# A change to a kernel

A Trainium2 kernel in raw Bass. Each change is traced through the code before it is run; then its result is given, and at the end why.

## The inputs

From the reference program:

~~~python
kernel_name = 'mk_adj_preln_d1_adj_r2_39692c'
_drawn_inputs = setup_inputs
def setup_inputs(seed: int=0):
    np.random.seed(seed)
    _w = jnp.asarray
    def _rec_inputs():
        import jax
        import jax.numpy as jnp
        _gk = jax.random.key(seed)
        x = -0.001547 + 1.001 * jax.random.normal(jax.random.fold_in(_gk, 1), (64, 128, 128), jnp.float32)
        _w = (1.0 + jnp.arange(128, dtype=jnp.float32)) ** (-0.5)
        _w = _w / _w.mean()
        _pij = jnp.clip(0.125 * _w[:, None] * _w[None, :], 0.0, 1.0)
        _a = jax.random.uniform(jax.random.fold_in(_gk, 2), (64, 128, 128)) < _pij
        _a = jnp.logical_or(_a, jnp.swapaxes(_a, -1, -2))
        _a = jnp.logical_or(_a, jnp.eye(128, dtype=bool))
        _af = _a.astype(jnp.float32)
        _af = _af * jax.random.uniform(jax.random.fold_in(_gk, 3), (64, 128, 128), jnp.float32, 0.05, 4.99997)
        adj = _af
        return (x, adj)
    x, adj = _rec_inputs()
    def _L0_gnn_setup():
        import jax, jax.numpy as jnp
        import numpy as np
        B, N, NAB, NF, NG = (8, 128, 128, 128, 64)
        CUTOFF = 5.0
        LN2 = float(np.log(2.0))
        def ssp(x):
            return jax.nn.softplus(x) - LN2
        key = jax.random.key(seed)
        ks = jax.random.split(key, 12)
        r = jax.random.normal(ks[0], (B, N, NAB), dtype=jnp.float32)
        e = jax.random.uniform(ks[1], (B, N, N), dtype=jnp.float32) * CUTOFF
        A = (jax.random.uniform(ks[2], (B, N, N)) < 0.3).astype(jnp.float32)
        s = 0.05
        W1 = jax.random.normal(ks[3], (NF, NG), dtype=jnp.float32) * s
        b1 = jnp.zeros((NF,), jnp.float32)
        W2 = jax.random.normal(ks[4], (NF, NF), dtype=jnp.float32) * s
        b2 = jnp.zeros((NF,), jnp.float32)
        Wa = jax.random.normal(ks[5], (NF, NAB), dtype=jnp.float32) * s
        Wd1 = jax.random.normal(ks[6], (NAB, NF), dtype=jnp.float32) * s
        bd1 = jnp.zeros((NAB,), jnp.float32)
        Wd2 = jax.random.normal(ks[7], (NAB, NAB), dtype=jnp.float32) * s
        bd2 = jnp.zeros((NAB,), jnp.float32)
        return {'r': r, 'e': e, 'A': A, 'W1': W1, 'b1': b1, 'W2': W2, 'b2': b2, 'Wa': Wa, 'Wd1': Wd1, 'bd1': bd1, 'Wd2': Wd2, 'bd2': bd2}
    _L0_gnn_all = _L0_gnn_setup()
    _L0_gnn_in = {k: v for k, v in _L0_gnn_all.items() if k in ('W1', 'b1', 'W2', 'b2', 'Wa', 'Wd1', 'bd1', 'Wd2', 'bd2')}
    del _L0_gnn_all
    return {'x': x, 'adj': adj, 'L0_gnn_W1': _L0_gnn_in['W1'], 'L0_gnn_b1': _L0_gnn_in['b1'], 'L0_gnn_W2': _L0_gnn_in['W2'], 'L0_gnn_b2': _L0_gnn_in['b2'], 'L0_gnn_Wa': _L0_gnn_in['Wa'], 'L0_gnn_Wd1': _L0_gnn_in['Wd1'], 'L0_gnn_bd1': _L0_gnn_in['bd1'], 'L0_gnn_Wd2': _L0_gnn_in['Wd2'], 'L0_gnn_bd2': _L0_gnn_in['bd2']}
def setup_inputs(seed=0):
    import zlib
    import numpy as np
    out = dict(_drawn_inputs(seed))
    spreads = {'L0_gnn_b1': (0.0, 0.1),
     'L0_gnn_b2': (0.0, 0.1),
     'L0_gnn_bd1': (0.0, 0.346),
     'L0_gnn_bd2': (0.0, 0.1)}
    factors = {}
    for name, (base, spread) in spreads.items():
        noise = np.random.default_rng([zlib.crc32(name.encode()), seed]).standard_normal(out[name].shape)
        drawn = base * np.exp(spread * noise) if base else spread * noise
        out[name] = jnp.asarray(drawn.astype(out[name].dtype))
    for name, factor in factors.items():
        out[name] = (out[name] * factor).astype(out[name].dtype)
    return out
~~~

## The kernel

This version passes the check below. Lines that stand in the diff are not repeated here, as marked.

~~~python
import numpy as np
import concourse.bass as bass
from concourse import mybir
from contextlib import ExitStack
B, N, F, M = 64, 128, 128, 64
P = 128
GROUPS = 4
ROWS = N // GROUPS
HALF = GROUPS * N
QUARTERS = 4
QT = 4
TILES = QUARTERS * QT
PAIRS = TILES // 2
CHUNKS = 4
RING = 4
R_RING = 4
CUTOFF = 5.0
OFFSETS = np.arange(M, dtype=np.float32) * np.float32(CUTOFF / (M - 1))
WIDTH = OFFSETS[1] - OFFSETS[0]
# ... lines 20 to 30 stand in the diff
def gnn_kernel(nc, x_t, adj_t, distances, weights, out_t):
    fp32 = mybir.dt.float32
    ALU = mybir.AluOpType
    ACT = mybir.ActivationFunctionType
    AX = mybir.AxisListType.X
    squares = nc.dram_tensor("squares", (B, PAIRS, 2, 2, HALF), fp32, kind="Internal").ap()
    ctx = ExitStack()
    with ctx:
        def sb(name, shape, dt=fp32):
            return ctx.enter_context(nc.sbuf_tensor(name, shape, dt))
        def ps(name, shape):
            return ctx.enter_context(nc.psum_tensor(name, shape, fp32))
        def sem(name):
            return ctx.enter_context(nc.semaphore(name))
        weights_sb = sb("weights_sb", [P, sum(COLUMNS.values())])
        def columns_of(name):
            names = list(COLUMNS)
            first = sum(COLUMNS[other] for other in names[:names.index(name)])
            return weights_sb[:, first:first + COLUMNS[name]]
        offs_col = columns_of("neg_offsets")
        b1_col, bd1_col = columns_of("b1"), columns_of("bd1")
        w1_nat = columns_of("w1")
        w1_sb = columns_of("w1_t")
        ident = columns_of("identity")
        wa_sb, w2_sb = columns_of("wa_t"), columns_of("w2_t")
        wd1_sb, wd2_sb = columns_of("wd1_t"), columns_of("wd2_t")
        b2_all, bd2_all = columns_of("b2"), columns_of("bd2")
        b2_col = sb("b2_col", [P, 1])
        w1_abs = sb("w1_abs", [P, M])
        b1_shift = sb("b1_shift", [P, 1])
        power_col = sb("power_col", [P, 1])
        z_bound = sb("z_bound", [P, 2])
        z_most = sb("z_most", [1, 1])
        z_safe = sb("z_safe", [1, 1], mybir.dt.int32)
        x_sb = sb("x_sb", [P, 2, F])
        adj_sb = sb("adj_sb", [P, 2, N])
        adj_sq = sb("adj_sq", [P, N])
        stats = sb("stats", [P, 6])
        mean_var = sb("mean_var", [P, 2])
        var_eps = sb("var_eps", [P, 1])
# ... lines 71 to 83 stand in the diff
        dist_wide = sb("dist_wide", [P, RING, 2, HALF])
        sq_wide = sb("sq_wide", [P, RING, 2, 2, HALF])
        sq = sb("sq", [P, 2, 2, HALF])
        gauss = sb("gauss", [P, 2, 2, HALF])
        soft = sb("soft", [P, CHUNKS * HALF])
        h = sb("h", [P, 2, CHUNKS, HALF])
        factor = sb("factor", [P, R_RING, 2, HALF])
        product = sb("product", [P, CHUNKS, HALF])
        z_ps = ps("z_ps", [P, CHUNKS, HALF])
        filt_ps = ps("filt_ps", [P, CHUNKS, HALF])
        z_all = z_ps[:, :, :].rearrange("p c e -> p (c e)")
        slot_a, slot_b = z_ps[:, CHUNKS - 1, 0:P], z_ps[:, CHUNKS - 1, P:2 * P]
        first_ps = filt_ps[:, 0, 0:P]
        bound_ps = filt_ps[0:1, 1, 0:P]
        b2_ps = filt_ps[:, 2, 0:P]
        weights_in = sem("weights_in")
        batch_in = sem("batch_in")
        cleared = sem("cleared")
        own_step = sem("own_step")
        bound_ready = sem("bound_ready")
        bound_row = sem("bound_row")
        flag_set = sem("flag_set")
        adj_squared = sem("adj_squared")
        squares_stored = sem("squares_stored")
        dist_in = [sem(f"dist_in_{k}") for k in range(RING)]
        sq_in = [sem(f"sq_in_{k}") for k in range(RING)]
        sq_done = sem("sq_done")
        gauss_done = sem("gauss_done")
        z_ready = sem("z_ready")
        z_taken = sem("z_taken")
        exp_done = sem("exp_done")
        clamp_done = sem("clamp_done")
        ln_done = sem("ln_done")
        h_done = sem("h_done")
        half_a = sem("half_a")
        half_b = sem("half_b")
        filt_a = sem("filt_a")
        filt_b = sem("filt_b")
# ... lines 122 to 141 stand in the diff
        STORES = 16 * 2 * QUARTERS
        def slots_before(b):
            return FIRST_SLOTS + SLOTS * b
        def loads_of(b, p, copies):
            return 16 * copies * ((PAIRS // RING) * b + p // RING + 1)
        block = ctx.enter_context(nc.Block())
        @block.sync
        def _(sp):
            def load(b, buf):
                sp.dma_start(x_sb[:, buf, :], x_t[:, b, :]).then_inc(batch_in, 16)
                flat = distances[b, :, :, :, :].rearrange("k u t (r e) -> (k u t r) e", e=N)
                sp.dma_start(adj_sb[:, buf, :], flat).then_inc(batch_in, 16)
            def load_dist(b, p):
                t = 2 * (p % 2)
                for u in range(2):
                    sp.dma_start(dist_wide[u * M:(u + 1) * M, p % RING, :, :],
                                 distances[b, p // 2, u, t:t + 2, :].partition_broadcast(M)).then_inc(dist_in[p % RING], 16)
            def store_squares(b):
                sp.wait_ge(adj_squared, b + 1)
                for k in range(QUARTERS):
                    for u in range(2):
                        rows = adj_sq[(2 * k + u) * 16:(2 * k + u + 1) * 16, :]
                        to = squares[b, 2 * k:2 * k + 2, u, :, :].rearrange("p t (r e) -> p (t r) e", e=N)
                        sp.dma_start(to, rows).then_inc(squares_stored, 16)
# ... lines 166 to 172 stand in the diff
                    if not last or ahead < PAIRS:
                        sp.wait_ge(sq_done, g + 3)
                        load_dist(b + ahead // PAIRS, ahead % PAIRS)
                    if p == 2 and not last:
                        store_squares(b + 1)
                    ahead = p + RING
                    if not last or ahead < PAIRS:
                        if ahead == PAIRS:
# ... lines 181 to 191 stand in the diff
            sp.dma_start(weights_sb[:, :], weights).then_inc(weights_in, 16)
            load_dist(0, 1)
            store_squares(0)
            load_dist(0, 2)
            load_dist(0, 3)
            sp.wait_ge(squares_stored, STORES)
            for p in range(RING):
                load_squares(0, p)
            sp.wait_ge(batch_in, LOADS)
            load(1, 1)
            for p in range(RING, RING + 2):
                sp.wait_ge(sq_done, p - RING + 1)
                load_dist(0, p)
# ... lines 205 to 237 stand in the diff
                pool.wait_ge(filt_taken, TAKEN_CREDIT - 2 * (R_RING - 1) + 2 * t)
# ... lines 239 to 300 stand in the diff
                    if not last:
# ... lines 302 to 323 stand in the diff
                if c == 1:
                    dve.wait_ge(filt_a, A_CREDIT + g + 1)
                else:
                    dve.wait_ge(filt_b, B_CREDIT + 3 * g + (c + 3) // 2)
                dve.wait_ge(factor_done, b * TILES + n + 1)
# ... lines 329 to 338 stand in the diff
                dve.wait_ge(exp_done, g + 1)
                nc.vector.tensor_scalar(soft[:, :], soft[:, :], EXP_CEILING, None, ALU.min).then_inc(clamp_done, 1)
            def softplus(g, buf):
                dve.wait_ge(ln_done, g + 1)
                nc.vector.scalar_tensor_tensor(out=h[:, buf, :, :].rearrange("p c e -> p (c e)"), in0=z_all,
                                               scalar=b1_shift[:, 0:1], in1=soft[:, :],
# ... lines 345 to 379 stand in the diff
            own(nc.vector.scalar_tensor_tensor(out=z_bound[:, 1:2], in0=b1_col[:, :], scalar=-1.0, in1=b1_col[:, :],
                                               op0=ALU.mult, op1=ALU.max))
# ... lines 382 to 416 stand in the diff
                if used is not None:
                    act.wait_ge(gauss_done, used)
                act.wait_ge(dist_in[p % RING], loads_of(b, p, 2))
                nc.scalar.activation(sq[:, p % 2, :, :], dist_wide[:, p % RING, :, :], ACT.Square,
                                     bias=offs_col[:, 0:1]).then_inc(sq_done, 1)
            def gaussians(b, p):
                act.wait_ge(sq_done, PAIRS * b + p + 1)
                nc.scalar.activation(gauss[:, p % 2, :, :], sq[:, p % 2, :, :], ACT.Exp, scale=COEFF).then_inc(gauss_done, 1)
            def exp_z(g, safe_z, read):
                act.wait_ge(z_ready, 2 * g + 2)
                if read is not None:
                    act.wait_ge(h_done, read)
                nc.scalar.activation(soft[:, :], z_all, ACT.Exp,
                                     bias=b1_col[:, 0:1]).then_inc(z_taken if safe_z else exp_done, 1)
            def ln_z(g, buf, safe_z):
                act.wait_ge(filt_a, A_CREDIT - 1 + g)
                act.wait_ge(filt_b, B_CREDIT - 3 + 3 * g)
                if safe_z:
                    act.wait_ge(z_taken, g + 1)
                    nc.scalar.activation(h[:, buf, :, :].rearrange("p c e -> p (c e)"), soft[:, :], ACT.Ln, bias=0.5,
                                         scale=0.5).then_inc(h_done, 1)
                else:
                    act.wait_ge(clamp_done, g + 1)
# ... lines 440 to 450 stand in the diff
                    more = not last or p + 2 < PAIRS
                    over = (p + 2) // PAIRS
                    if more:
                        square(b + over, (p + 2) % PAIRS, g + 1)
                    ln_z(g, p % 2, safe_z)
                    if more:
                        gaussians(b + over, (p + 2) % PAIRS)
                    if p == STEP_EXP:
                        exp_hidden(slots_before(b) + 1)
                    if p == STEP_LN:
                        ln_hidden(b + 1)
                    if not last or p + 1 < PAIRS:
                        exp_z(g + 1, safe_z, g + 1)
            nc.scalar.preload_act_table_set("natural_log_exp_and_others")
            act.wait_ge(cleared, 4)
            act.wait_ge(weights_in, WEIGHTS)
            for p in range(2):
                square(0, p, None)
                gaussians(0, p)
            act.wait_ge(flag_set, 1)
            safe = act.value_load(z_safe[0:1, 0:1], min_val=0, max_val=1)
            with act.If(safe > 0):
                exp_z(0, True, None)
                with act.Fori(0, B - 1) as b:
                    batch(b, False, True)
                batch(B - 1, True, True)
            with act.Else():
                exp_z(0, False, None)
                with act.Fori(0, B - 1) as b:
                    batch(b, False, False)
                batch(B - 1, True, False)
            exp_hidden(slots_before(B - 1) + 3)
            ln_hidden(B + 1)
        @block.tensor
        def _(pe):
            def filter1(buf, c):
                t, u = c // 2, c % 2
                rows = slice(u * M, (u + 1) * M)
                return nc.tensor.matmul(z_ps[:, c, :], w1_sb[rows, :], gauss[rows, buf, t, :], start=True, stop=True)
            def filter2(buf, c, part, first):
                rows = slice(part * M, (part + 1) * M)
# ... lines 492 to 518 stand in the diff
                more = not last or p + 2 < PAIRS
                pe.wait_ge(h_done, g + 1)
                pe.wait_ge(filt_taken, TAKEN_CREDIT - 3 + CHUNKS * g)
                filter2(buf, 0, low, True).then_inc(half_a, 1)
                pe.wait_ge(filt_taken, TAKEN_CREDIT - 2 + CHUNKS * g)
                filter2(buf, 1, high, True).then_inc(half_b, 1)
                pe.wait_ge(filt_taken, TAKEN_CREDIT - 1 + CHUNKS * g)
                filter2(buf, 2, low, True).then_inc(half_a, 1)
                pe.wait_ge(half_a, 3 * g + 1)
                filter2(buf, 0, high, False).then_inc(filt_b, 1)
                pe.wait_ge(half_b, g + 1)
                filter2(buf, 1, low, False).then_inc(filt_a, 1)
                pe.wait_ge(half_a, 3 * g + 2)
# ... lines 532 to 538 stand in the diff
                pe.wait_ge(filt_taken, TAKEN_CREDIT + CHUNKS * g)
                filter2(buf, 3, low, True).then_inc(half_a, 1)
                if more:
                    if p == SLOT_FIRST:
                        pe.wait_ge(slot_done, slots_before(b) + 2 - last)
                    if p == SLOT_SECOND:
                        pe.wait_ge(slot_done, slots_before(b) + 4 - 2 * last)
                    filter1(buf, 3).then_inc(z_ready, 1)
                    filter1(buf, 2).then_inc(z_ready, 1)
                pe.wait_ge(half_a, 3 * g + 3)
# ... lines 549 to 555 stand in the diff
            nc.tensor.matmul(bound_ps, z_bound[:, 0:1], ident[:, :], start=True, stop=True).then_inc(bound_row, 1)
            nc.tensor.transpose(b2_ps, b2_all[:, :], ident[:, :]).then_inc(slot_ready, 1)
            transpose_x(0, first_ps)
            pe.wait_ge(gauss_done, 1)
            filter1(0, 0)
            filter1(0, 1)
            filter1(0, 2).then_inc(z_ready, 1)
            filter1(0, 3).then_inc(z_ready, 1)
            pe.wait_ge(slot_done, 2)
            project(first_ps)
            pe.wait_ge(slot_done, FIRST_SLOTS)
            pe.wait_ge(flag_set, 1)
            pe.wait_ge(z_taken, 1)
            pe.wait_ge(gauss_done, 2)
            filter1(1, 0)
# ... lines 571 to 582 stand in the diff
    from concourse.bass_utils import run_bass_kernel_spmd
    distances = adj.reshape(B, GROUPS, QUARTERS, QT, 2, N).transpose(0, 2, 4, 3, 1, 5).reshape(B, QUARTERS, 2, QT, HALF)
    parts = {
        "neg_offsets": np.tile(-OFFSETS, 2).reshape(P, 1), "b1": L0_gnn_b1.reshape(P, 1), "bd1": L0_gnn_bd1.reshape(P, 1),
        "w1": L0_gnn_W1, "w1_t": np.tile(L0_gnn_W1.T, (2, 1)), "identity": np.eye(P, dtype=np.float32),
        "wa_t": L0_gnn_Wa.T, "w2_t": L0_gnn_W2.T, "wd1_t": L0_gnn_Wd1.T, "wd2_t": L0_gnn_Wd2.T,
        "b2": np.tile(L0_gnn_b2, (P, 1)), "bd2": np.tile(L0_gnn_bd2, (P, 1)),
    }
    arrays = {
        "x_t": x.transpose(1, 0, 2), "adj_t": adj.transpose(2, 0, 1), "distances": distances,
        "weights": np.concatenate([parts[name] for name in COLUMNS], axis=1),
    }
    arrays = {k: np.ascontiguousarray(v) for k, v in arrays.items()}
    nc = bacc.Bacc("TRN2", target_bir_lowering=False, num_devices=1)
    args = [nc.dram_tensor(k, v.shape, mybir.dt.from_np(v.dtype), kind="ExternalInput").ap() for k, v in arrays.items()]
    out_t = nc.dram_tensor("out_t", (P, B, F), mybir.dt.float32, kind="ExternalOutput").ap()
    gnn_kernel(nc, *args, out_t)
    got = run_bass_kernel_spmd(nc, [arrays], core_ids=[0]).results[0]["out_t"]
    return np.ascontiguousarray(got.transpose(1, 0, 2))
~~~

## The check

Each version is built for the chip and then run in the instruction-level simulator with its race detector on. The run must end, and the outputs must be finite and agree with the reference within bounds. A version can fail by a data race, a semaphore race, a deadlock, NaN or inf, wrong values, a read of memory that it has not written, or a refusal by the build. The simulator fills memory that was never written with NaN and refuses most reads of bytes that still belong to an earlier tile.

## Change 1, to the kernel above

~~~diff
--- before.py
+++ after.py
@@ -20,11 +20,12 @@
 COEFF = float(np.float32(-0.5) / (WIDTH * WIDTH))
 LN2 = 0.6931471805599453
 EXP_CEILING = 2.0 ** 60
+HIDDEN_CEILING = 40.0
 SAFE_Z = 40.0
 EPS = 1e-5
 SLOT_FIRST, SLOT_SECOND = 2, 5
-STEP_STATS, STEP_NORM, STEP_SQUARE_A = 0, 1, 1
-STEP_EXP, STEP_CEILING, STEP_LN, STEP_SOFTPLUS = 3, 3, 4, 4
+STEP_STATS, STEP_EXP, STEP_LN = 6, 3, 4
+TILE_X_BD2, TILE_SQUARES, TILE_RSTD, TILE_NORM = 0, 1, 2, 3
 SLOTS = 4
 COLUMNS = {"neg_offsets": 1, "b1": 1, "bd1": 1, "w1": M, "w1_t": F, "identity": P, "wa_t": F, "w2_t": F,
            "wd1_t": F, "wd2_t": F, "b2": F, "bd2": F}
@@ -71,13 +72,13 @@
         rstd = sb("rstd", [P, 1])
         xn = sb("xn", [P, F])
         xnt = sb("xnt", [P, N])
-        rft_next = sb("rft_next", [P, N])
-        rft = sb("rft", [P, N])
-        zeros = sb("zeros", [P, N])
-        x_bd2 = sb("x_bd2", [P, 4, F])
-        y_now = sb("y_now", [P, N])
-        yt = sb("yt", [P, N])
-        zd = sb("zd", [P, N])
+        xc = sb("xc", [P, F])
+        rft = sb("rft", [P, 2, N])
+        x_bd2 = sb("x_bd2", [P, 2, F])
+        yt = sb("yt", [P, 2, N])
+        bd1_over = sb("bd1_over", [P, 1])
+        zd_low = sb("zd_low", [P, N])
+        zd_over = sb("zd_over", [P, N])
         soft_d = sb("soft_d", [P, N])
         hd = sb("hd", [P, N])
         out_sb = sb("out_sb", [P, F])
@@ -122,20 +123,19 @@
         filt_taken = sem("filt_taken")
         factor_done = sem("factor_done")
         summed = sem("summed")
-        y_ready = sem("y_ready")
-        rft_set = sem("rft_set")
+        x_bd2_done = sem("x_bd2_done")
         slot_ready = sem("slot_ready")
         slot_done = sem("slot_done")
+        stats_done = sem("stats_done")
         mean_done = sem("mean_done")
+        centred = sem("centred")
         var_ready = sem("var_ready")
         rstd_done = sem("rstd_done")
         xn_done = sem("xn_done")
         soft_d_exp = sem("soft_d_exp")
-        soft_d_cut = sem("soft_d_cut")
-        soft_d_ln = sem("soft_d_ln")
         hd_done = sem("hd_done")
         out_written = sem("out_written")
-        A_CREDIT, B_CREDIT, TAKEN_CREDIT, Y_CREDIT, OUT_CREDIT = 2, 6, 16, 1, 32
+        A_CREDIT, B_CREDIT, TAKEN_CREDIT, SUM_CREDIT, X_CREDIT, OUT_CREDIT = 2, 6, 16, 4, 1, 32
         FIRST_SLOTS = 3
         LOADS = 16 * 2
         WEIGHTS = 16
@@ -166,7 +166,7 @@
             def load_squares(b, p):
                 sp.dma_start(sq_wide[:, p % RING, :, :, :],
                              squares[b, p, :, :, :].partition_broadcast(P)).then_inc(sq_in[p % RING], 16)
-            def batch(b, following, last):
+            def batch(b, odd, following, last):
                 for p in range(PAIRS):
                     g = b * PAIRS + p
                     ahead = p + 6
@@ -181,11 +181,11 @@
                             sp.wait_ge(squares_stored, STORES * (b + 2))
                         sp.wait_ge(factor_done, 2 * g + 2)
                         load_squares(b + ahead // PAIRS, ahead % PAIRS)
-                    if p == SLOT_FIRST + 1 and following is not None:
-                        sp.wait_ge(xn_done, b + 1)
+                    if p == 0 and following is not None:
+                        sp.wait_ge(x_bd2_done, X_CREDIT + b + 1)
+                        sp.wait_ge(centred, b + 1)
                         sp.wait_ge(adj_squared, b + 1)
-                        sp.wait_ge(rstd_done, b + 1)
-                        load(following, b % 2)
+                        load(following, odd)
             sp.sem_inc(out_written, OUT_CREDIT)
             load_dist(0, 0)
             load(0, 0)
@@ -205,33 +205,39 @@
             def store(b, count):
                 sp.wait_ge(slot_done, count)
                 sp.dma_start(out_t[:, b, :], out_sb[:, :]).then_inc(out_written, 16)
-            batch(0, 2, False)
-            with sp.Fori(1, B - 2) as b:
-                batch(b, b + 2, False)
-                store(b - 1, slots_before(b + 1))
-            batch(B - 2, None, False)
+            batch(0, 0, 2, False)
+            batch(1, 1, 3, False)
+            store(0, slots_before(2))
+            with sp.Fori(2, B - 3, 2) as even:
+                for odd in range(2):
+                    batch(even + odd, odd, even + odd + 2, False)
+                    store(even + odd - 1, slots_before(even + odd + 1))
+            batch(B - 2, 0, None, False)
             store(B - 3, slots_before(B - 1))
-            batch(B - 1, None, True)
+            batch(B - 1, 1, None, True)
             store(B - 2, slots_before(B - 1) + 2)
             store(B - 1, slots_before(B - 1) + 4)
             sp.wait_ge(out_written, OUT_CREDIT + 16 * B)
         @block.gpsimd
         def _(pool):
-            def norm_help(b):
-                nc.gpsimd.tensor_tensor(x_bd2[:, b % 4, :], x_sb[:, b % 2, :], bd2_all[:, :], ALU.add)
+            def add_bd2(b, odd):
+                nc.gpsimd.tensor_tensor(x_bd2[:, odd, :], x_sb[:, odd, :], bd2_all[:, :], ALU.add).then_inc(x_bd2_done, 1)
+            def square_adj(b, odd, stored):
+                if stored is not None:
+                    pool.wait_ge(squares_stored, stored)
+                nc.gpsimd.tensor_tensor(adj_sq[:, :], adj_sb[:, odd, :], adj_sb[:, odd, :],
+                                        ALU.mult).then_inc(adj_squared, 1)
+            def centre(b, odd):
                 pool.wait_ge(var_ready, b + 1)
                 nc.gpsimd.tensor_tensor(rstd[:, :], var_eps[:, :], power_col[:, :], ALU.pow).then_inc(rstd_done, 1)
-            def square_adj(b, stored):
-                if stored is not None:
-                    pool.wait_ge(squares_stored, stored)
-                nc.gpsimd.tensor_tensor(adj_sq[:, :], adj_sb[:, b % 2, :], adj_sb[:, b % 2, :],
-                                        ALU.mult).then_inc(adj_squared, 1)
-            def take_rft(b):
-                pool.drain()
-                pool.wait_ge(slot_done, slots_before(b))
-                nc.gpsimd.tensor_tensor(rft[:, :], rft_next[:, :], zeros[:, :], ALU.add).then_inc(rft_set, 1)
-                pool.wait_ge(rft_set, b + 1)
-            def factors(b, n):
+                nc.gpsimd.tensor_tensor(xc[:, :], x_sb[:, odd, :], mean_var[:, 0:1].broadcast_to([P, F]),
+                                        ALU.subtract).then_inc(centred, 1)
+            def normalise(b):
+                pool.wait_ge(rstd_done, b + 1)
+                pool.wait_ge(centred, b + 1)
+                nc.gpsimd.tensor_tensor(xn[:, :], xc[:, :], rstd[:, 0:1].broadcast_to([P, F]),
+                                        ALU.mult).then_inc(xn_done, 1)
+            def factors(b, odd, n):
                 t = b * TILES + n
                 p = n // 2
                 pool.wait_ge(sq_in[p % RING], loads_of(b, p, 1))
@@ -239,62 +245,65 @@
                 nc.gpsimd.tensor_tensor(
                     factor[:, n % R_RING, :, :].rearrange("p u (c j) -> p u c j", c=GROUPS),
                     sq_wide[:, p % RING, :, n % 2, :].rearrange("p u (c j) -> p u c j", c=GROUPS),
-                    rft[:, None, None, :].broadcast_to([P, 2, GROUPS, N]), ALU.mult).then_inc(factor_done, 1)
-            def batch(b, last):
-                take_rft(b)
+                    rft[:, odd, None, None, :].broadcast_to([P, 2, GROUPS, N]), ALU.mult).then_inc(factor_done, 1)
+            def batch(b, odd, last):
+                pool.wait_ge(slot_done, slots_before(b))
                 for n in range(TILES):
-                    factors(b, n)
+                    factors(b, odd, n)
+                    if n == TILE_X_BD2:
+                        add_bd2(b, odd)
                     if last:
                         continue
-                    if n == 2 * STEP_STATS + 1:
+                    if n == TILE_SQUARES:
                         pool.wait_ge(batch_in, LOADS * (b + 2))
-                        norm_help(b + 1)
-                    if n == 2 * STEP_SQUARE_A + 1:
-                        square_adj(b + 1, STORES * (b + 1))
+                        square_adj(b + 1, 1 - odd, STORES * (b + 1))
+                    if n == TILE_RSTD:
+                        centre(b + 1, 1 - odd)
+                    if n == TILE_NORM:
+                        normalise(b + 1)
+            pool.sem_inc(x_bd2_done, X_CREDIT)
+            pool.sem_inc(xn_done, X_CREDIT)
             pool.wait_ge(batch_in, LOADS)
-            square_adj(0, None)
+            square_adj(0, 0, None)
             pool.wait_ge(weights_in, WEIGHTS)
             pool.wait_ge(cleared, 4)
-            norm_help(0)
-            with pool.Fori(0, B - 1) as b:
-                batch(b, False)
-            batch(B - 1, True)
+            centre(0, 0)
+            normalise(0)
+            with pool.Fori(0, B - 3, 2) as even:
+                for odd in range(2):
+                    batch(even + odd, odd, False)
+            batch(B - 2, 0, False)
+            batch(B - 1, 1, True)
         @block.vector
         def _(dve):
             dve.sem_inc(filt_taken, TAKEN_CREDIT)
-            nc.vector.memset(yt[:, :], 0.0).then_inc(cleared, 1)
-            nc.vector.memset(x_bd2[:, 3, :], 0.0).then_inc(cleared, 1)
-            nc.vector.memset(zeros[:, :], 0.0).then_inc(cleared, 1)
+            dve.sem_inc(summed, SUM_CREDIT)
+            nc.vector.memset(yt[:, :, :], 0.0).then_inc(cleared, 1)
+            nc.vector.memset(x_bd2[:, 1, :], 0.0).then_inc(cleared, 1)
+            nc.vector.memset(hd[:, :], 0.0).then_inc(cleared, 1)
             nc.vector.memset(power_col[:, :], -0.5).then_inc(cleared, 1)
-            def norm_stats(b):
-                nc.vector.bn_stats(stats[:, :], x_sb[:, b % 2, :])
-                dve.drain()
+            def norm_stats(b, odd):
+                nc.vector.bn_stats(stats[:, :], x_sb[:, odd, :]).then_inc(stats_done, 1)
+            def norm_mean(b):
+                dve.wait_ge(stats_done, b + 1)
+                dve.wait_ge(xn_done, X_CREDIT + b)
                 nc.vector.bn_aggr(mean_var[:, :], stats[:, :]).then_inc(mean_done, 1)
+            def norm_var(b):
                 dve.wait_ge(mean_done, b + 1)
                 nc.vector.tensor_scalar(var_eps[:, :], mean_var[:, 1:2], EPS, None, ALU.add).then_inc(var_ready, 1)
-            def normalise(b):
-                dve.wait_ge(rstd_done, b + 1)
-                nc.vector.tensor_scalar(xn[:, :], x_sb[:, b % 2, :], mean_var[:, 0:1], rstd[:, 0:1],
-                                        ALU.subtract, ALU.mult).then_inc(xn_done, 1)
             def take_x(src):
                 nc.vector.tensor_scalar(xnt[:, :], src, 0.0, None, ALU.max).then_inc(slot_done, 1)
-            def take_rf(b, src):
-                if b is not None:
-                    dve.wait_ge(rft_set, b)
-                nc.vector.tensor_copy(rft_next[:, :], src).then_inc(slot_done, 1)
+            def take_rf(odd, src):
+                nc.vector.tensor_copy(rft[:, odd, :], src).then_inc(slot_done, 1)
             def take_hidden(src):
-                nc.vector.tensor_scalar(zd[:, :], src, bd1_col[:, 0:1], None, ALU.add).then_inc(slot_done, 1)
-            def cut_hidden(turn):
-                dve.wait_ge(soft_d_exp, turn)
-                nc.vector.tensor_scalar(soft_d[:, :], soft_d[:, :], EXP_CEILING, None, ALU.min).then_inc(soft_d_cut, 1)
-            def softplus_hidden(turn):
-                dve.wait_ge(soft_d_ln, turn)
-                nc.vector.scalar_tensor_tensor(out=hd[:, :], in0=zd[:, :], scalar=-LN2, in1=soft_d[:, :],
-                                               op0=ALU.add, op1=ALU.max).then_inc(hd_done, 1)
-            def take_out(b, src, written):
+                nc.vector.tensor_scalar(zd_over[:, :], src, bd1_over[:, 0:1], 0.0, ALU.add, ALU.max)
+                nc.vector.tensor_scalar(zd_low[:, :], src, bd1_col[:, 0:1], HIDDEN_CEILING, ALU.add,
+                                        ALU.min).then_inc(slot_done, 1)
+            def take_out(b, odd, src, written):
+                dve.wait_ge(x_bd2_done, X_CREDIT + b + 1)
                 dve.wait_ge(out_written, written)
-                nc.vector.tensor_tensor(out_sb[:, :], src, x_bd2[:, b % 4, :], ALU.add).then_inc(slot_done, 1)
-            def slot(b, p, last):
+                nc.vector.tensor_tensor(out_sb[:, :], src, x_bd2[:, odd, :], ALU.add).then_inc(slot_done, 1)
+            def slot(b, odd, p, last):
                 if p == SLOT_FIRST:
                     dve.wait_ge(slot_ready, slots_before(b) + 2 - last)
                     take_hidden(slot_b)
@@ -302,22 +311,9 @@
                         take_x(slot_a)
                 if p == SLOT_SECOND:
                     dve.wait_ge(slot_ready, slots_before(b) + 4 - 2 * last)
-                    take_out(b + 3, slot_b, 16 * b + 16)
+                    take_out(b - 1, 1 - odd, slot_b, 16 * b + 16)
                     if not last:
-                        take_rf(b + 1, slot_a)
-            def take_y(b):
-                dve.wait_ge(summed, CHUNKS * PAIRS * b)
-                nc.vector.tensor_copy(yt[:, :], y_now[:, :]).then_inc(y_ready, 1)
-            def between(b, p, last):
-                if p == STEP_STATS and not last:
-                    dve.wait_ge(batch_in, LOADS * (b + 2))
-                    norm_stats(b + 1)
-                if p == STEP_NORM and not last:
-                    normalise(b + 1)
-                if p == STEP_CEILING:
-                    cut_hidden(b + 1)
-                if p == STEP_SOFTPLUS:
-                    softplus_hidden(b + 1)
+                        take_rf(1 - odd, slot_a)
             def chunk(b, p, c):
                 g = b * PAIRS + p
                 n = 2 * p + c // 2
@@ -329,10 +325,10 @@
                 nc.vector.scalar_tensor_tensor(
                     out=product[:, c, :], in0=filt_ps[:, c, :], scalar=b2_col[:, 0:1],
                     in1=factor[:, n % R_RING, c % 2, :], op0=ALU.add, op1=ALU.mult).then_inc(filt_taken, 1)
-            def add_up(b, p, c):
+            def add_up(b, odd, p, c):
                 first = 2 * (2 * p + c // 2) + c % 2
                 dve.wait_ge(filt_taken, TAKEN_CREDIT + CHUNKS * (b * PAIRS + p) + c + 1)
-                nc.vector.tensor_reduce(y_now[:, first:first + (GROUPS - 1) * ROWS + 1:ROWS],
+                nc.vector.tensor_reduce(yt[:, odd, first:first + (GROUPS - 1) * ROWS + 1:ROWS],
                                         product[:, c, :].rearrange("p (r j) -> p r j", r=GROUPS), AX,
                                         ALU.add).then_inc(summed, 1)
             def clamp(g):
@@ -345,35 +341,48 @@
                                                op0=ALU.add, op1=ALU.max).then_inc(h_done, 1)
                 dve.wait_ge(h_done, g + 1)
                 dve.sem_inc(z_taken, 1)
-            def batch(b, last, safe_z):
-                dve.wait_ge(y_ready, Y_CREDIT + b)
+            def batch(b, odd, ahead, last, safe_z):
                 for p in range(PAIRS):
+                    norm_now = p == STEP_STATS and ahead
                     chunk(b, p, 0)
                     if p > 0:
-                        add_up(b, p - 1, 3)
+                        add_up(b, odd, p - 1, 3)
                     if safe_z:
-                        slot(b, p, last)
+                        slot(b, odd, p, last)
+                    if norm_now:
+                        dve.wait_ge(batch_in, LOADS * (b + 3))
+                        norm_stats(b + 2, odd)
                     chunk(b, p, 1)
-                    add_up(b, p, 0)
+                    add_up(b, odd, p, 0)
+                    if norm_now:
+                        norm_mean(b + 2)
                     chunk(b, p, 2)
-                    add_up(b, p, 1)
+                    add_up(b, odd, p, 1)
+                    if norm_now:
+                        norm_var(b + 2)
                     if not safe_z:
                         if not last or p + 1 < PAIRS:
                             clamp(b * PAIRS + p + 1)
                             softplus(b * PAIRS + p + 1, (p + 1) % 2)
-                        slot(b, p, last)
-                    between(b, p, last)
+                        slot(b, odd, p, last)
                     chunk(b, p, 3)
-                    add_up(b, p, 2)
-                add_up(b, PAIRS - 1, 3)
-                take_y(b + 1)
+                    add_up(b, odd, p, 2)
+                add_up(b, odd, PAIRS - 1, 3)
+            def batches(safe_z):
+                with dve.Fori(0, B - 3, 2) as even:
+                    for odd in range(2):
+                        batch(even + odd, odd, True, False, safe_z)
+                batch(B - 2, 0, False, False, safe_z)
+                batch(B - 1, 1, False, True, safe_z)
             steps = [0]
             def own(instruction):
                 steps[0] += 1
                 instruction.then_inc(own_step, 1)
                 dve.wait_ge(own_step, steps[0])
             dve.wait_ge(batch_in, LOADS)
-            norm_stats(0)
+            norm_stats(0, 0)
+            norm_mean(0)
+            norm_var(0)
             dve.wait_ge(weights_in, WEIGHTS)
             own(nc.vector.scalar_tensor_tensor(out=w1_abs[:, :], in0=w1_nat[:, :], scalar=-1.0, in1=w1_nat[:, :],
                                                op0=ALU.mult, op1=ALU.max))
@@ -382,35 +391,33 @@
             own(nc.vector.tensor_reduce(z_bound[:, 0:1], w1_abs[:, :], AX, ALU.add))
             nc.vector.tensor_tensor(z_bound[:, 0:1], z_bound[:, 0:1], z_bound[:, 1:2], ALU.add).then_inc(bound_ready, 1)
             own(nc.vector.tensor_scalar(b1_shift[:, :], b1_col[:, :], -LN2, None, ALU.add))
+            own(nc.vector.tensor_scalar(bd1_over[:, :], bd1_col[:, :], -HIDDEN_CEILING, None, ALU.add))
             dve.wait_ge(bound_row, 1)
             own(nc.vector.tensor_reduce(z_most[:, :], bound_ps, AX, ALU.max))
             nc.vector.tensor_scalar(z_safe[:, :], z_most[:, :], SAFE_Z, None, ALU.is_le).then_inc(flag_set, 1)
-            normalise(0)
             dve.wait_ge(slot_ready, 1)
             nc.vector.tensor_copy(b2_col[:, :], b2_ps[:, 0:1]).then_inc(slot_done, 1)
             dve.wait_ge(slot_ready, 2)
             take_x(first_ps)
             dve.wait_ge(slot_ready, 3)
-            take_rf(None, first_ps)
+            take_rf(0, first_ps)
+            dve.wait_ge(batch_in, 2 * LOADS)
+            norm_stats(1, 1)
+            norm_mean(1)
+            norm_var(1)
             dve.wait_ge(slot_done, FIRST_SLOTS)
             dve.wait_ge(flag_set, 1)
             safe = dve.value_load(z_safe[0:1, 0:1], min_val=0, max_val=1)
             with dve.If(safe > 0):
-                with dve.Fori(0, B - 1) as b:
-                    batch(b, False, True)
-                batch(B - 1, True, True)
+                batches(True)
             with dve.Else():
                 clamp(0)
                 softplus(0, 0)
-                with dve.Fori(0, B - 1) as b:
-                    batch(b, False, False)
-                batch(B - 1, True, False)
+                batches(False)
             dve.wait_ge(slot_ready, slots_before(B - 1) + 3)
             take_hidden(slot_b)
-            cut_hidden(B + 1)
-            softplus_hidden(B + 1)
             dve.wait_ge(slot_ready, slots_before(B - 1) + 4)
-            take_out(B - 1, slot_b, 16 * B + 16)
+            take_out(B - 1, 1, slot_b, 16 * B + 16)
         @block.scalar
         def _(act):
             def square(b, p, used):
@@ -440,11 +447,10 @@
                     nc.scalar.activation(soft[:, :], soft[:, :], ACT.Ln, bias=0.5, scale=0.5).then_inc(ln_done, 1)
             def exp_hidden(count):
                 act.wait_ge(slot_done, count)
-                nc.scalar.activation(soft_d[:, :], zd[:, :], ACT.Exp).then_inc(soft_d_exp, 1)
+                nc.scalar.activation(soft_d[:, :], zd_low[:, :], ACT.Exp).then_inc(soft_d_exp, 1)
             def ln_hidden(turn):
-                act.wait_ge(soft_d_cut, turn)
-                nc.scalar.activation(soft_d[:, :], soft_d[:, :], ACT.Ln, bias=0.5,
-                                     scale=0.5).then_inc(soft_d_ln, 1)
+                act.wait_ge(soft_d_exp, turn)
+                nc.scalar.activation(hd[:, :], soft_d[:, :], ACT.Ln, bias=0.5, scale=0.5).then_inc(hd_done, 1)
             def batch(b, last, safe_z):
                 for p in range(PAIRS):
                     g = b * PAIRS + p
@@ -492,27 +498,28 @@
                 return nc.tensor.matmul(filt_ps[:, c, :], w2_sb[rows, :], h[rows, buf, c, :],
                                         start=first, stop=not first)
             def transpose_x(b, to):
-                pe.wait_ge(xn_done, b + 1)
+                pe.wait_ge(xn_done, X_CREDIT + b + 1)
                 nc.tensor.transpose(to, xn[:, :], ident[:, :]).then_inc(slot_ready, 1)
             def project(to):
                 nc.tensor.matmul(to, wa_sb[:, :], xnt[:, :], start=True, stop=True).then_inc(slot_ready, 1)
-            def hidden(turn):
-                pe.wait_ge(y_ready, turn)
-                nc.tensor.matmul(slot_b, wd1_sb[:, :], yt[:, :], start=True, stop=True).then_inc(slot_ready, 1)
+            def hidden(odd, sums):
+                pe.wait_ge(summed, SUM_CREDIT + sums)
+                nc.tensor.matmul(slot_b, wd1_sb[:, :], yt[:, odd, :], start=True, stop=True).then_inc(slot_ready, 1)
             def output(turn):
                 pe.wait_ge(hd_done, turn)
-                nc.tensor.matmul(slot_b, hd[:, :], wd2_sb[:, :], start=True, stop=True).then_inc(slot_ready, 1)
-            def slot(b, p, last):
+                nc.tensor.matmul(slot_b, zd_over[:, :], wd2_sb[:, :], start=True, stop=False)
+                nc.tensor.matmul(slot_b, hd[:, :], wd2_sb[:, :], start=False, stop=True).then_inc(slot_ready, 1)
+            def slot(b, odd, p, last):
                 if p == SLOT_FIRST:
                     if not last:
                         transpose_x(b + 1, slot_a)
-                    hidden(Y_CREDIT + b)
+                    hidden(1 - odd, CHUNKS * PAIRS * b)
                 if p == SLOT_SECOND:
                     if not last:
                         pe.wait_ge(slot_done, slots_before(b) + 2)
                         project(slot_a)
                     output(b + 1)
-            def pair(b, p, last):
+            def pair(b, odd, p, last):
                 g = b * PAIRS + p
                 buf = p % 2
                 low, high = 0, 1
@@ -532,7 +539,7 @@
                 filter2(buf, 2, high, False).then_inc(filt_b, 1)
                 if more:
                     pe.wait_ge(z_taken, g + 2)
-                    slot(b, p, last)
+                    slot(b, odd, p, last)
                     pe.wait_ge(gauss_done, g + 3)
                     filter1(buf, 0)
                     filter1(buf, 1)
@@ -549,7 +556,6 @@
                 filter2(buf, 3, high, False).then_inc(filt_b, 1)
             pe.sem_inc(filt_a, A_CREDIT)
             pe.sem_inc(filt_b, B_CREDIT)
-            pe.sem_inc(y_ready, Y_CREDIT)
             pe.wait_ge(cleared, 4)
             pe.wait_ge(weights_in, WEIGHTS)
             pe.wait_ge(bound_ready, 1)
@@ -571,12 +577,15 @@
             filter1(1, 1)
             filter1(1, 2).then_inc(z_ready, 1)
             filter1(1, 3).then_inc(z_ready, 1)
-            with pe.Fori(0, B - 1) as b:
-                for p in range(PAIRS):
-                    pair(b, p, False)
+            with pe.Fori(0, B - 3, 2) as even:
+                for odd in range(2):
+                    for p in range(PAIRS):
+                        pair(even + odd, odd, p, False)
             for p in range(PAIRS):
-                pair(B - 1, p, True)
-            hidden(Y_CREDIT + B)
+                pair(B - 2, 0, p, False)
+            for p in range(PAIRS):
+                pair(B - 1, 1, p, True)
+            hidden(1, CHUNKS * PAIRS * B)
             output(B + 1)
 def kernel(x, adj, L0_gnn_W1, L0_gnn_b1, L0_gnn_W2, L0_gnn_b2, L0_gnn_Wa, L0_gnn_Wd1, L0_gnn_bd1, L0_gnn_Wd2, L0_gnn_bd2):
     import concourse.bacc as bacc
~~~

### Trace

1. The hunks, in order.
 - Constants: `HIDDEN_CEILING`, the step names and the `TILE_*` names.
 - Buffers: `xc`, two-slot `rft`, `x_bd2` and `yt`, plus `bd1_over`, `zd_low`, `zd_over`. `rft_next`, `zeros`, `y_now`, `zd` are removed.
 - Semaphores: `x_bd2_done`, `stats_done`, `centred` are new. `y_ready`, `rft_set`, `soft_d_cut`, `soft_d_ln` are removed. `summed`, `x_bd2_done` and `xn_done` get credits.
 - SP: `load(following, odd)` moves from p=3 to p=0 with new waits, and the loop is unrolled by two.
 - Pool: `add_bd2`, `centre`, `normalise`, no `take_rft`.
 - Vector: statistics run two batches ahead at p=6, sums go straight to `yt`, and the hidden layer is split at 40.
 - Scalar: Ln writes `hd`.
 - Tensor: `output` becomes two accumulating matmuls, and `hidden` waits on `summed`.

2. Loop coverage. `Fori(0, B - 3, 2)` is 0, 2, ..., 60, so batches 0 to 61, followed by 62 and 63. SP runs 0 and 1, then 2 to 61, then 62 and 63, with loads 2 to 63. Its stores are 0, then 1 to 60, then 61, 62, 63. The counts agree.

3. Hidden arithmetic. For v = src + bd1, `zd_low` = min(v, 40) and `zd_over` = max(v-40, 0). Ln(0.5·exp(40)+0.5) is 40-LN2, and adding v-40 gives v-LN2. exp(40) is about 2.4e17, below the earlier ceiling 2^60. `bd1_over` is written through `own` before use. The sum is right.

4. Output accumulation. Does the second matmul add? `slot_a` and `slot_b` share bank 3. `project(slot_a)` is issued earlier; then the first output matmul has `start=True`, and the second follows directly with `start=False`. The Trainium skill page on PSUM says the first clears the bank's bits and sets those of its columns, so the second adds. Nothing accumulates in `slot_a` meanwhile.

5. `zd_over` has no increment of its own. The next Vector instruction writes `zd_low` and increments `slot_done`; Scalar waits for that, then `hd_done` releases Tensor. The Vector queue is strict FIFO and both writes are similar in length, so the later completion covers the earlier. Reuse: the next `take_hidden` follows `slot_ready` of a later `hidden`, issued after `output`.

6. `yt`. Batch b writes slot b%2; `hidden(1 - odd, 32*b)` waits for 4+32b, which is all sums of batch b-1. For b=0 it waits for 4, the credit, and reads slot 1, zeroed under `cleared`. Batch b+1 rewrites that slot only after `take_hidden` in batch b waited on `slot_ready`. Final wait: 4+2048, met by 64 batches of 32.

7. `rft`. `take_rf(1 - odd)` in batch b at p=5 overwrites the slot batch b-1 used. By then Vector has waited for `factor_done` beyond 16b, so batch b-1's factors are finished. Pool enters the next batch at `slots_before(b+1)` = 7+4b, the count after `take_rf`.

8. `x_bd2`. `add_bd2(b)` overwrites what `take_out(b-2)` read in batch b-1, whose `slot_done` is inside `slots_before(b)`. `take_out(b-1)` waits for 1+b: at b=0 the credit suffices and slot 1 is the memset. The last wait is 65, equal to 64+1.

9. Statistics chain. At p=6 of batch b, `norm_mean(b+2)` waits for `xn_done` 1+b+2, reached by `normalise(b+1)` in Pool's tile 3 of the same batch. `centre(b+1)` waits for `var_ready` b+2, posted in batch b-1, or in the prelude for b=0. No cycle appears. `mean_var` and `rstd` are reused only after the previous `xn_done`. `xn` for b+1 is overwritten after `slots_before(b)`, which follows the transpose of b.

10. Overwrite of `x_sb` by `load(b+2)`. Readers of what the load overwrites are `norm_stats(b)`, `centre(b)` and `add_bd2(b)` in `x_sb`, and `square_adj(b)` in `adj_sb`. The three SP waits cover them, with statistics ahead of `centred`. The bytes are safe.

11. `batch_in` is one semaphore for all loads. Can `load(b+2)` be in flight while `load(b+1)` is, with a wait for LOADS*(b+2) outstanding? The Trainium skill page on DMA warns that two DMAs sharing a semaphore let the later one's early increments fill the count, and that the same issuing queue gives no completion order.
 For b ≥ 1: SP needs `x_bd2_done` b+2, so `factors(b, 0)` has run, and it needed `filt_taken` 16-6+32b = 10+32b, that is 26 chunks of batch b-1. Chunk 26 is p=6, c=1, issued after `norm_stats(b+1)` waited for LOADS*(b+2). So `load(b+1)` has landed first. This closes.

12. The same for b=0. SP issues `load(1, 1)`, then in `batch(0, 0, 2, False)` at p=0 waits:
 - `sq_done` 3: Scalar needs `flag_set`, `z_ready` 2, `gauss_done` 1 and `dist_in[2]`, none touching load 1.
 - `factor_done` 2: `factors(0, 0)` and `(0, 1)` need `slot_done` 3, `sq_in[0]`, and `filt_taken` 10 and 12, both within the credit 16.
 - `x_bd2_done` 2: `add_bd2(0)` follows `factors(0, 0)`.
 - `centred` 1 and `adj_squared` 1: batch 0 only.
 Pool's wait for `batch_in` 64 stands at `TILE_SQUARES`, after both factors and `add_bd2(0)`. Vector's `dve.wait_ge(batch_in, 2 * LOADS)` stands after `take_rf(0, first_ps)`, which gives `slot_done` 3. So neither wait for 64 precedes any of SP's conditions.

13. Consequence: `load(2, 0)` can be issued while `load(1, 1)` is unfinished. Both waits for 64 can then be met by a mix, such as 20 increments of load 1 and 12 of load 2, and `norm_stats(1, 1)` and `square_adj(1, ...)` read incomplete tiles. Does another line order it? `load_squares(0, 0)` was issued before load 1, and the extra `load_dist` calls use other semaphores. The printed lines show none.

14. The prior schedule, for comparison: `load` stood at p=3, where `factor_done` 8 needed `filt_taken` 24, so 8 real chunks. Vector had then passed its wait for 64 at p=0, and Pool its own at tile 1. The move to p=0 removed exactly this. The prelude's `sp.wait_ge(batch_in, LOADS)` separates loads 0 and 1, but no equivalent separates 1 and 2.

15. Weighing. Values, slots and progress hold. The one gap is the first trip: increments of `load(2, 0)` are unordered with the waits for 64. Real timing probably lets load 1 land first, so the numbers may come out right, and a detector going only by actual timing could miss it. The forecast is a semaphore race on `batch_in`.

Verdict before the run: it fails with a semaphore race (chance of passing: 36 in 100).

### Result

The version failed with a semaphore race.

~~~text
SemaphoreRace: DVE (I-1201) waits for semaphore $101 batch_in >= 64, which can be met by SP (I-79) (incremented it to 48), SP (I-80) (incremented it to 64) and also by SP (I-95) (incremented it to 80), SP (I-96) (incremented it to 96): on hardware the wait may pass after either.
~~~

## Trying a fix

Step 13 found this fault: `dve.wait_ge(batch_in, 2 * LOADS)` is I-1201's wait for 64, load 1 raises the count to 48 and 64, and `load(2, 0)` to 80 and 96. SP must see load 1 complete before issuing load 2; waiting there also protects Pool's wait.

~~~diff
--- before.py
+++ after.py
@@ -186,4 +186,5 @@
                         sp.wait_ge(centred, b + 1)
                         sp.wait_ge(adj_squared, b + 1)
+                        sp.wait_ge(batch_in, LOADS * (b + 2))
                         load(following, odd)
             sp.sem_inc(out_written, OUT_CREDIT)
~~~

At batch b, exactly loads 0 to b+1 have been issued, so the new count LOADS * (b + 2) needs every one of their increments and no later one. The next load's increments therefore follow those that Vector and Pool count. Load 1 stands in the prelude and depends on nothing behind the new wait, so no cycle arises. The remaining risk is a second fault in the new hidden-layer or statistics chain, which the race could have hidden. Chance of passing: 85 in 100.

The patched version passed the check.

The pass confirms that the wait for load `b + 1` ends the race on `batch_in`; the patched version was not run on a chip. The patch is a cure and keeps the move to `p == 0`. It gives up overlap in the first trip only, such as that of loads 1 and 2, since step 11 shows that later trips had this order already. A wait by SP for `2 * LOADS` directly after the prelude's `load(1, 1)`, not tried, should also close it, since by step 11 only the first trip lacked the order.

## Why change 1 failed

The rule is the one in step 11, and the message bears it out: with two DMAs in flight on one semaphore, early increments of the later one can fill the count, and one issuing queue gives no completion order. Before the change, the waits at `p == 3` kept load 2 behind both waits for load 1.

A chip could be harmed: the wait could pass before `x_sb` slot 1 has landed, so `norm_stats(1, 1)` could read old or unfilled bytes (not run).

The trace in hindsight. The forecast was right. Steps 12 and 13 decided it, and step 11 correctly cleared later batches.

One reason is unsupported: in step 5, "the later completion covers the earlier" needs no writes "similar in length"; the strict FIFO queue, with the increment on the later Vector write, carries it. The Trainium skill's page on the Vector engine calls the gap between Vector starts no data-visibility fence. The patched version keeps the `zd_over` lines and passes, so the check accepts them; that does not prove the argument from length.

Step 15 left open whether a detector would see the race; the result settles that this one does.

To carry over. When a change issues a load earlier, check for every trip, the first included, that every wait on the previous load's count has passed, that the issue is ordered after that load's increments, by the issuer's own wait or through another engine's, or that the two loads increment different semaphores. Here the first trip differed: its waits on batch 0's work did not reach back to load 1, while those of later trips did so through Vector's wait (step 11).
